# Tile order of the attention matmuls on TensorE, and the waits on `added` that guard residual reads and reuse of the accumulator banks

A Trainium2 kernel in raw Bass, reviewed for correctness before it was run.

## The reference

~~~python
import numpy as np
import jax
import jax.numpy as jnp
def _softmax(x, axis=-1):
    return jax.nn.softmax(x, axis=axis)
def _gelu(x):
    return jax.nn.gelu(x, approximate=True)
def _silu(x):
    return jax.nn.silu(x)
def _sigmoid(x):
    return jax.nn.sigmoid(x)
def _layernorm(x, axis=-1, eps=1e-05):
    m = jnp.mean(x, axis=axis, keepdims=True)
    v = jnp.var(x, axis=axis, keepdims=True)
    return (x - m) / jnp.sqrt(v + eps)
def _scatter_add(tgt, idx, src, axis=0):
    return tgt.at[idx].add(src)
def _segment_sum(src, seg, n):
    return jax.ops.segment_sum(src, seg, n)
kernel_name = 'mk_flamingo_gated_d1_seqx_r4_5ab9d2'
def setup_inputs(seed: int=0):
    np.random.seed(seed)
    _w = jnp.asarray
    def _rec_inputs():
        import jax
        import jax.numpy as jnp
        _rk = jax.random.key(seed)
        x = -0.000125 + 0.9999 * jax.random.normal(jax.random.fold_in(_rk, 1), (2, 512, 1024), jnp.float32)
        _lenS = 512 - jax.random.randint(jax.random.fold_in(_rk, 7), (2,), 0, max(1, 512 // 4) + 1, jnp.int32)
        _lenS2 = 1024 - jax.random.randint(jax.random.fold_in(_rk, 8), (2,), 0, max(1, 1024 // 4) + 1, jnp.int32)
        _ctx_4096P = jax.random.normal(jax.random.fold_in(_rk, 11), (2, 16, 1024), jnp.float32)
        _ctx_4096c = jax.random.dirichlet(jax.random.fold_in(_rk, 511), 0.3 * jnp.ones((16,), jnp.float32), (2, 1024))
        _ctx_4096t = jnp.einsum('bsk,bkd->bsd', _ctx_4096c, _ctx_4096P)
        _ctx_4096t = _ctx_4096t * jax.lax.rsqrt(jnp.mean(jnp.square(_ctx_4096t)) + 1e-12) * 0.953939
        ctx_4096 = -5.72187e-05 + 0.999849 * (_ctx_4096t + 0.3 * jax.random.normal(jax.random.fold_in(_rk, 611), (2, 1024, 1024), jnp.float32))
        _g = jax.random.normal(jax.random.fold_in(_rk, 9001), (2, 1), jnp.float32)
        _g = jnp.sign(_g) * jnp.maximum(jnp.abs(_g), 1.0) + (_g == 0) * 1.0
        g_xattn = _g[0]
        g_ffn = _g[1]
        return (x, ctx_4096, g_xattn, g_ffn)
    x, ctx_4096, g_xattn, g_ffn = _rec_inputs()
    def _L0_xattn_setup():
        import jax, jax.numpy as jnp
        import numpy as np
        QMIN = 0.0
        QMAX = 255.0
        def fake_quant(x, scale, zp):
            s = scale.reshape(())
            z = zp.reshape(())
            q = jnp.clip(jnp.round(x / s + z), QMIN, QMAX)
            return (q - z) * s
        key = jax.random.key(seed)
        k1, k2 = jax.random.split(key)
        B, M, K, N = (4, 512, 1024, 1024)
        x1 = jax.random.normal(k1, (B, M, K), dtype=jnp.float32)
        x2 = jax.random.normal(k2, (B, K, N), dtype=jnp.float32)
        x1_scale = jnp.full((1,), 8.0 / 255.0, dtype=jnp.float32)
        x1_zp = jnp.full((1,), 128.0, dtype=jnp.float32)
        x2_scale = jnp.full((1,), 8.0 / 255.0, dtype=jnp.float32)
        x2_zp = jnp.full((1,), 128.0, dtype=jnp.float32)
        return {'x1': x1, 'x2': x2, 'x1_scale': x1_scale, 'x1_zp': x1_zp, 'x2_scale': x2_scale, 'x2_zp': x2_zp}
    _L0_xattn_all = _L0_xattn_setup()
    _L0_xattn_in = {k: v for k, v in _L0_xattn_all.items() if k in ('x1_scale', 'x1_zp', 'x2_scale', 'x2_zp')}
    del _L0_xattn_all
    def _L0_ffn_setup():
        import jax, jax.numpy as jnp
        import numpy as np
        def sparsemax(z):
            E = z.shape[-1]
            z_sorted = -jnp.sort(-z, axis=-1)
            z_cum = jnp.cumsum(z_sorted, axis=-1)
            k = jnp.arange(1, E + 1, dtype=z.dtype)
            support = 1.0 + k * z_sorted > z_cum
            k_z = jnp.sum(support, axis=-1, keepdims=True)
            tau_sum = jnp.take_along_axis(z_cum, k_z.astype(jnp.int32) - 1, axis=-1)
            tau = (tau_sum - 1.0) / k_z.astype(z.dtype)
            return jnp.maximum(z - tau, 0.0)
        key = jax.random.key(seed)
        ks = jax.random.split(key, 6)
        B, S, D_IN, D_OUT, E, R = (8, 512, 1024, 1024, 8, 16)
        x = jax.random.normal(ks[0], (B, S, D_IN), dtype=jnp.float32)
        W_base = jax.random.normal(ks[1], (D_OUT, D_IN), dtype=jnp.float32) * D_IN ** (-0.5)
        b_base = jax.random.normal(ks[2], (D_OUT,), dtype=jnp.float32) * 0.01
        W_router = jax.random.normal(ks[3], (E, D_IN), dtype=jnp.float32) * D_IN ** (-0.5)
        b_router = jnp.zeros((E,), dtype=jnp.float32)
        lora_A = jax.random.normal(ks[4], (E, D_IN, R), dtype=jnp.float32) * D_IN ** (-0.5)
        lora_B = jnp.zeros((E, R, D_OUT), dtype=jnp.float32)
        return {'x': x, 'W_base': W_base, 'b_base': b_base, 'W_router': W_router, 'b_router': b_router, 'lora_A': lora_A, 'lora_B': lora_B}
    _L0_ffn_all = _L0_ffn_setup()
    _L0_ffn_in = {k: v for k, v in _L0_ffn_all.items() if k in ('W_base', 'b_base', 'W_router', 'b_router', 'lora_A', 'lora_B')}
    del _L0_ffn_all
    return {'x': x, 'ctx_4096': ctx_4096, 'g_xattn': g_xattn, 'g_ffn': g_ffn, 'L0_xattn_x1_scale': _L0_xattn_in['x1_scale'], 'L0_xattn_x1_zp': _L0_xattn_in['x1_zp'], 'L0_xattn_x2_scale': _L0_xattn_in['x2_scale'], 'L0_xattn_x2_zp': _L0_xattn_in['x2_zp'], 'L0_ffn_W_base': _L0_ffn_in['W_base'], 'L0_ffn_b_base': _L0_ffn_in['b_base'], 'L0_ffn_W_router': _L0_ffn_in['W_router'], 'L0_ffn_b_router': _L0_ffn_in['b_router'], 'L0_ffn_lora_A': _L0_ffn_in['lora_A'], 'L0_ffn_lora_B': _L0_ffn_in['lora_B']}
def reference(x, ctx_4096, g_xattn, g_ffn, L0_xattn_x1_scale, L0_xattn_x1_zp, L0_xattn_x2_scale, L0_xattn_x2_zp, L0_ffn_W_base, L0_ffn_b_base, L0_ffn_W_router, L0_ffn_b_router, L0_ffn_lora_A, L0_ffn_lora_B):
    import jax
    import jax.numpy as jnp
    def _L0_xattn_ref(x1, x2, x1_scale, x1_zp, x2_scale, x2_zp):
        import jax, jax.numpy as jnp
        import numpy as np
        QMIN = 0.0
        QMAX = 255.0
        def fake_quant(x, scale, zp):
            s = scale.reshape(())
            z = zp.reshape(())
            q = jnp.clip(jnp.round(x / s + z), QMIN, QMAX)
            return (q - z) * s
        q1 = fake_quant(x1, x1_scale, x1_zp)
        q2 = fake_quant(x2, x2_scale, x2_zp)
        return jnp.matmul(q1, q2)
    def _L0_ffn_ref(x, W_base, b_base, W_router, b_router, lora_A, lora_B):
        import jax, jax.numpy as jnp
        import numpy as np
        def sparsemax(z):
            E = z.shape[-1]
            z_sorted = -jnp.sort(-z, axis=-1)
            z_cum = jnp.cumsum(z_sorted, axis=-1)
            k = jnp.arange(1, E + 1, dtype=z.dtype)
            support = 1.0 + k * z_sorted > z_cum
            k_z = jnp.sum(support, axis=-1, keepdims=True)
            tau_sum = jnp.take_along_axis(z_cum, k_z.astype(jnp.int32) - 1, axis=-1)
            tau = (tau_sum - 1.0) / k_z.astype(z.dtype)
            return jnp.maximum(z - tau, 0.0)
        base_out = jnp.einsum('bsd,od->bso', x, W_base) + b_base
        logits = jnp.einsum('bsd,ed->bse', x, W_router) + b_router
        weights = sparsemax(logits)
        h = jnp.einsum('bsd,edr->bser', x, lora_A)
        expert_out = jnp.einsum('bser,bse,ero->bso', h, weights, lora_B)
        return base_out + expert_out
    x = x + jnp.tanh(g_xattn[0]) * _L0_xattn_ref(_layernorm(x, axis=-1), ctx_4096, L0_xattn_x1_scale, L0_xattn_x1_zp, L0_xattn_x2_scale, L0_xattn_x2_zp)
    x = x + jnp.tanh(g_ffn[0]) * _L0_ffn_ref(_layernorm(x, axis=-1), L0_ffn_W_base, L0_ffn_b_base, L0_ffn_W_router, L0_ffn_b_router, L0_ffn_lora_A, L0_ffn_lora_B)
    return x
_drawn_inputs = setup_inputs
def setup_inputs(seed=0):
    import zlib
    import numpy as np
    out = dict(_drawn_inputs(seed))
    spreads = {'L0_ffn_b_router': (0.0, 0.8), 'L0_ffn_lora_B': (0.0, 0.572)}
    factors = {'L0_ffn_b_base': 64.0, 'L0_ffn_W_router': 4.44, 'L0_ffn_lora_A': 4.023}
    for name, (base, spread) in spreads.items():
        noise = np.random.default_rng([zlib.crc32(name.encode()), seed]).standard_normal(out[name].shape)
        drawn = base * np.exp(spread * noise) if base else spread * noise
        out[name] = jnp.asarray(drawn.astype(out[name].dtype))
    for name, factor in factors.items():
        out[name] = (out[name] * factor).astype(out[name].dtype)
    return out
~~~

## The kernel before

This version failed with a data race:

~~~text
PsumBankConflict: PSUM bank conflict (core 0): DVE READ(acc10) and the earlier PE WRITE(acc10) both use PSUM bank 3, partitions 0-31, and nothing orders them: the earlier instruction is PE instruction #76 and engine DVE is only synchronized with PE instructions through #63. Two engines may not access one 2048-byte PSUM bank within the same 32-partition quadrant at the same time, reads included and whether or not their bytes overlap (here partitions 0-127 on PE and 0-127 on DVE): the bank is one single-ported RAM per partition and the hardware does not arbitrate. On trn2 the NEFF runs to completion and NRT reports TRAINIUM_NC_ERROR_TYPE_PSUM_COLLISION (NRT_EXEC_COMPLETED_WITH_ERR, code 1004), a colliding read can return corrupted data and a colliding Activation or DVE write is mostly dropped; measured for every pairing of a PE write, an Activation read or write and a DVE read or write in one block, clean across quadrants and across banks. Order the two with a semaphore wait, or put them on different banks. (neuron-cc's scheduler fences such pairs, in a pass concourse does not run; Tile serializes the accesses to each PSUM bank.)
Prior Instruction I-998 :  PE Matmult out=[dt.float32@acc10_set:[[512, 128], [1, 512]]] in=[dt.float16@ctxq_set+3072:[[16384, 128], [1, 512]], dt.float16@qT_set+1408:[[2048, 128], [1, 128]]] start_tensor_calc=False stop_tensor_calc=False tile_size=(128, 128) tile_position=(0, 0) 
[cut]
~~~

~~~python
import concourse.bass as bass
from concourse import mybir
from contextlib import ExitStack
FP32 = mybir.dt.float32
FP32R = mybir.dt.float32r
FP16 = mybir.dt.float16
UINT8 = mybir.dt.uint8
INT32 = mybir.dt.int32
ALU = mybir.AluOpType
ACT = mybir.ActivationFunctionType
AX = mybir.AxisListType
P = 128
HALF = 512
EPS = 1e-5
MID = 128.0
N_SCALARS = 6
RING = 6
def flamingo_layer(nc, x, ctx, scalars, weights, b_base, lora_b, out):
    B, S, D = x.shape
    KC = D // P
    TILES = B * S // P
    TPB = S // P
    PAIRS = TILES // 2
    NH = D // HALF
    WC = weights.shape[1]
    ARW = WC - D
    ER = lora_b.shape[0]
    E = ARW - ER
    R = ER // E
    WIDE = 400
    CUTS = [0, WC - 2 * WIDE, WC - WIDE, WC]
    G = len(CUTS) - 1
    FIRST, SECOND, THIRD = range(G)
    HWT_AT = HALF - P
    assert CUTS[1] <= HWT_AT and ARW < CUTS[1]
    def group_cols(g):
        at = max(CUTS[g], ARW)
        return slice(at - ARW, CUTS[g + 1] - ARW), slice(at - CUTS[g], CUTS[g + 1] - CUTS[g])
    x_rows = x.rearrange("b (t p) d -> p (b t) d", p=P)
    out_rows = out.rearrange("b (t p) d -> p (b t) d", p=P)
    ctx_rows = ctx.rearrange("b (k p) n -> p b k n", p=P)
    w_rows = weights.rearrange("(k p) c -> p k c", p=P)
    KP = KC // 2
    items = [("ctx", b, k) for b in range(B) for k in range(KC)]
    items += [("w", g, kp) for g in (FIRST, SECOND) for kp in range(KP)]
    items += [("lb", 0, 0)] + [("w", THIRD, kp) for kp in range(KP)]
    FIRST_W = B * KC
    N_W = len(items) - FIRST_W
    BY_VECTOR = KP + 2
    with ExitStack() as stack:
        def sb(name, shape, dt):
            return stack.enter_context(nc.sbuf_tensor(name, shape, dt))
        def pb(name, shape, dt):
            return stack.enter_context(nc.psum_tensor(name, shape, dt))
        def sem(name):
            return stack.enter_context(nc.semaphore(name))
        xs = sb("xs", [P, TILES, D], FP32)
        ring = sb("ring", [P, RING, D], FP32)
        ctx_u8 = sb("ctx_u8", [P, 2, D], UINT8)
        ctxq = sb("ctxq", [P, B, KC, D], FP16)
        q_u8 = sb("q_u8", [P, 2, D], UINT8)
        q_16 = sb("q_16", [P, 2, D], FP16)
        qT = sb("qT", [P, 2, KC, P], FP16)
        col_term = sb("col_term", [P, B, D], FP32)
        w_hi = sb("w_hi", [P, KC, WC], FP32R)
        w_lo = sb("w_lo", [P, KC, WC], FP32R)
        lb_hi = sb("lb_hi", [P, D], FP32R)
        lb_lo = sb("lb_lo", [P, D], FP32R)
        xT_hi = sb("xT_hi", [P, 2, KC, P], FP32R)
        xT_lo = sb("xT_lo", [P, 2, KC, P], FP32R)
        hwT_hi = sb("hwT_hi", [P, P], FP32R)
        hwT_lo = sb("hwT_lo", [P, P], FP32R)
        late = ctxq[:, 0, :, :].rearrange("p k n -> p (k n)").bitcast(FP32)
        xn = late[:, 0:2 * D].rearrange("p (i d) -> p i d", i=2)
        bias = late[:, 2 * D:3 * D]
        hw = late[:, 3 * D:3 * D + ER]
        ident16 = sb("ident16", [P, P], FP16)
        ident32 = sb("ident32", [P, P], FP32)
        ones16 = sb("ones16", [P, P], FP16)
        sc = sb("sc", [P, N_SCALARS + E], FP32)
        cc = sb("cc", [P, 12], FP32)
        th = sb("th", [P, 2], FP32)
        inv_k = sb("inv_k", [P, E], FP32)
        ones_e = sb("ones_e", [P, E], FP32)
        rowsum = sb("rowsum", [P, TILES], FP32)
        row_term = sb("row_term", [P, TILES], FP32)
        stats = sb("stats", [P, 2, NH, 6], FP32)
        mv = sb("mv", [P, 2, 2], FP32)
        var_e = sb("var_e", [P, 2], FP32)
        rs = sb("rs", [P, 2], FP32)
        sd = sb("sd", [P, 2], FP32)
        qa = sb("qa", [P, 2, 2], FP32)
        qm = sb("qm", [P, 2, 2], FP32)
        stats2 = sb("stats2", [P, 2, NH, 6], FP32)
        mv2 = sb("mv2", [P, 2, 2], FP32)
        var2 = sb("var2", [P, 2], FP32)
        rs2 = sb("rs2", [P, 2], FP32)
        minus_half = sb("minus_half", [P, 2], FP32)
        lg = sb("lg", [P, E], FP32)
        lg_sorted = sb("lg_sorted", [P, E], FP32)
        cum = sb("cum", [P, E], FP32)
        cand = sb("cand", [P, E], FP32)
        tau = sb("tau", [P, 1], FP32)
        ew = sb("ew", [P, E], FP32)
        S1, Z1, S2, Z2 = (sc[:, i:i + 1] for i in range(4))
        b_router = sc[:, N_SCALARS:N_SCALARS + E]
        INV1, INV2, NZS1, C, D1, D2, CD1, CD2, NKZ1, SS = (cc[:, i:i + 1] for i in range(10))
        TX, TF = th[:, 0:1], th[:, 1:2]
        acc = [[pb(f"acc{s}{n}", [P, HALF], FP32) for n in range(G)] for s in range(2)]
        xbank = [pb(f"xbank{n}", [P, HALF], FP32) for n in range(NH)]
        qbank = acc[0][2][:, :].bitcast(FP16).rearrange("p (k c) -> p k c", c=P)
        def first_bank(t):
            bank = acc[t % 2][FIRST]
            return bank[:, 0:ER], bank[:, ER:ARW], bank[:, HWT_AT:HWT_AT + P]
        small_in = sem("small_in")
        x_in = [sem(f"x_in{p}") for p in range(PAIRS)]
        ring_in = [sem(f"ring_in{s}") for s in range(RING)]
        tanh_ready = sem("tanh_ready")
        consts_ready = sem("consts_ready")
        ident_zero = sem("ident_zero")
        ident_ready = sem("ident_ready")
        bias_ready = sem("bias_ready")
        vec = sem("vec")
        ctx_rounded = [sem("ctx_rounded0"), sem("ctx_rounded1")]
        ctx_ready = sem("ctx_ready")
        q_rounded = sem("q_rounded")
        q16_ready = sem("q16_ready")
        q_turned = sem("q_turned")
        qT_ready = sem("qT_ready")
        attn_half = sem("attn_half")
        added = sem("added")
        colsum_done = sem("colsum_done")
        col_ready = sem("col_ready")
        w_hi_done = sem("w_hi_done")
        w_lo_done = [sem("w_lo_done_v"), sem("w_lo_done_g")]
        moments = sem("moments")
        q_scale = sem("q_scale")
        rows_ready = sem("rows_ready")
        moments2 = sem("moments2")
        rs2_ready = sem("rs2_ready")
        gp = sem("gp")
        xn_ready = sem("xn_ready")
        biased = sem("biased")
        x_turned = sem("x_turned")
        xT_hi_done = sem("xT_hi_done")
        xT_lo_done = sem("xT_lo_done")
        first_done = sem("first_done")
        hw_ready = sem("hw_ready")
        hw_turned = sem("hw_turned")
        hwT_hi_done = sem("hwT_hi_done")
        hwT_lo_done = sem("hwT_lo_done")
        layer_part = sem("layer_part")
        stored = sem("stored")
        block = stack.enter_context(nc.Block())
        def ring_ready(eng, i):
            eng.wait_ge(ring_in[i % RING], 16 * (i // RING + 1))
        def low_ready(eng, i):
            n = i - FIRST_W + 1
            eng.wait_ge(w_lo_done[0], min(n, BY_VECTOR))
            if n > BY_VECTOR:
                eng.wait_ge(w_lo_done[1], n - BY_VECTOR)
        def ring_part(i):
            kind, g, _ = items[i]
            slot = ring[:, i % RING, :]
            if kind == "w":
                width = CUTS[g + 1] - CUTS[g]
                return slot[:, 0:2 * width].rearrange("p (k c) -> p k c", c=width)
            return slot
        def split_out(i):
            kind, g, kp = items[i]
            if kind == "lb":
                return lb_hi[:, :], lb_lo[:, :]
            at = (slice(None), slice(2 * kp, 2 * kp + 2), slice(CUTS[g], CUTS[g + 1]))
            return w_hi[at], w_lo[at]
        LB_ITEM = FIRST_W + 2 * KP
        def w_item(g, kp):
            return FIRST_W + g * KP + kp + (g == THIRD)
        X_AFTER = {2: 1, KC + 1: 2, KC + 5: 3}
        @block.sync
        def _(sp):
            sp.dma_start(sc[:, :], scalars).then_inc(small_in, 16)
            sp.dma_start(xs[:, 0:2, :], x_rows[:, 0:2, :]).then_inc(x_in[0], 16)
            for i, (kind, a, b) in enumerate(items):
                j = i - RING
                if j >= FIRST_W:
                    low_ready(sp, j)
                elif j >= 0:
                    sp.wait_ge(ctx_rounded[j // KC], j % KC + 1)
                if kind == "ctx":
                    src = ctx_rows[:, a, b, :]
                elif kind == "lb":
                    src = lora_b
                else:
                    src = w_rows[:, 2 * b:2 * b + 2, CUTS[a]:CUTS[a + 1]]
                sp.dma_start(ring_part(i), src).then_inc(ring_in[i % RING], 16)
                if i in X_AFTER:
                    p = X_AFTER[i]
                    sp.dma_start(xs[:, 2 * p:2 * p + 2, :], x_rows[:, 2 * p:2 * p + 2, :]).then_inc(x_in[p], 16)
                if i == FIRST_W + KP:
                    sp.wait_ge(attn_half, NH * TPB)
                    sp.dma_start(bias[:, :], b_base.partition_broadcast(P)).then_inc(small_in, 16)
            (c1, _), (c2, _), (c3, _) = (group_cols(g) for g in range(G))
            early, late_cols = slice(c1.start, c2.stop), c3
            for t in range(TILES):
                for cols, n in ((early, 2), (late_cols, 3)):
                    sp.wait_ge(added, NH * TILES + G * t + n)
                    sp.dma_start(out_rows[:, t, cols], xs[:, t, cols]).then_inc(stored, 16)
            sp.wait_ge(stored, 16 * TILES * 2)
        @block.gpsimd
        def _(pool):
            pool.memset(ident16[:, :], 0.0).then_inc(ident_zero, 1)
            pool.memset(ident32[:, :], 0.0).then_inc(ident_zero, 1)
            pool.memset(ones16[:, :], 1.0).then_inc(ident_ready, 1)
            pool.wait_ge(ident_zero, 2)
            for m in (ident16, ident32):
                pool.affine_select(out=m[:, :], in_=m[:, :], compare_op=ALU.not_equal, fill=1.0, base=0,
                                   pattern=[[-1, P]], channel_multiplier=1).then_inc(ident_ready, 1)
            pool.memset(minus_half[:, :], -0.5).then_inc(gp, 1)
            step = [1]
            def then_wait(ins):
                step[0] += 1
                ins.then_inc(gp, 1)
                pool.wait_ge(gp, step[0])
            def q_scales(p):
                pool.wait_ge(moments, p + 1)
                then_wait(pool.tensor_scalar(var_e[:, :], mv[:, :, 1], 1.0, EPS, ALU.mult, ALU.add))
                then_wait(pool.tensor_tensor(rs[:, :], var_e[:, :], minus_half[:, :], ALU.pow))
                pool.tensor_scalar(qa[:, p % 2, :], rs[:, :], INV1, 1.0, ALU.mult, ALU.mult)
                then_wait(pool.tensor_tensor(sd[:, :], var_e[:, :], rs[:, :], ALU.mult))
                for i in range(2):
                    ins = pool.tensor_scalar(qm[:, p % 2, i:i + 1], sd[:, i:i + 1], NZS1, mv[:, i, 0:1],
                                             ALU.mult, ALU.add)
                ins.then_inc(q_scale, 1)
            def ctx_to_16(b, k):
                pool.wait_ge(ctx_rounded[b], k + 1)
                pool.tensor_scalar(ctxq[:, b, k, :], ctx_u8[:, k % 2, :], 1.0, -MID, ALU.mult, ALU.add)\
                    .then_inc(ctx_ready, 1)
            def rsqrt2(t):
                i = slice(t % 2, t % 2 + 1)
                pool.wait_ge(moments2, t + 1)
                then_wait(pool.tensor_scalar(var2[:, i], mv2[:, t % 2, 1:2], 1.0, EPS, ALU.mult, ALU.add))
                pool.tensor_tensor(rs2[:, i], var2[:, i], minus_half[:, 0:1], ALU.pow).then_inc(rs2_ready, 1)
            def add_bias(t):
                pool.wait_ge(xn_ready, t + 1)
                pool.tensor_tensor(xs[:, t, :], xs[:, t, :], bias[:, :], ALU.add).then_inc(biased, 1)
            def low_part(i):
                pool.wait_ge(w_hi_done, i - FIRST_W + 1)
                hi, lo = split_out(i)
                pool.tensor_tensor(lo, ring_part(i), hi.bitcast(FP32), ALU.subtract).then_inc(w_lo_done[1], 1)
            pool.wait_ge(consts_ready, 1)
            q_scales(0)
            for k in range(4):
                ctx_to_16(0, k)
            q_scales(1)
            for k in range(4, KC):
                ctx_to_16(0, k)
            for k in range(2):
                ctx_to_16(1, k)
            rsqrt2(0)
            rsqrt2(1)
            for k in range(2, 4):
                ctx_to_16(1, k)
            q_scales(2)
            for k in range(4, KC):
                ctx_to_16(1, k)
            q_scales(3)
            for i in range(FIRST_W + BY_VECTOR, len(items)):
                low_part(i)
            pool.wait_ge(bias_ready, 1)
            for t in range(2):
                add_bias(t)
            for t in range(2, TILES):
                rsqrt2(t)
                add_bias(t)
        @block.scalar
        def _(act):
            act.wait_ge(small_in, 16)
            act.activation(th[:, :], sc[:, 4:6], ACT.Tanh).then_inc(tanh_ready, 1)
            def q_to_16(t):
                act.wait_ge(q_rounded, t + 1)
                if t >= 2:
                    act.wait_ge(q_turned, t - 1)
                act.activation(q_16[:, t % 2, :], q_u8[:, t % 2, :], ACT.Copy,
                               accum_out=rowsum[:, t:t + 1]).then_inc(q16_ready, 1)
            def q_out(t):
                act.wait_ge(q_turned, t + 1)
                if t >= 2:
                    act.wait_ge(attn_half, NH * (t - 1))
                act.activation(qT[:, t % 2, :, :], qbank[:, :, :], ACT.Copy, bias=-MID).then_inc(qT_ready, 1)
            def col_out(b):
                act.wait_ge(colsum_done, b + 1)
                for n in range(NH):
                    act.activation(col_term[:, b, n * HALF:(n + 1) * HALF], xbank[n][:, :], ACT.Copy, scale=CD1)\
                       .then_inc(col_ready, 1)
            def round_ctx(b, k):
                i = b * KC + k
                ring_ready(act, i)
                act.wait_ge(ctx_ready, i - 1)
                act.activation(ctx_u8[:, k % 2, :], ring_part(i), ACT.Identity, bias=Z2, scale=INV2)\
                   .then_inc(ctx_rounded[b], 1)
            def high_part(i):
                hi, _ = split_out(i)
                ring_ready(act, i)
                act.activation(hi, ring_part(i), ACT.Copy).then_inc(w_hi_done, 1)
            act.wait_ge(consts_ready, 1)
            q_to_16(0)
            q_to_16(1)
            q_out(0)
            q_out(1)
            q_to_16(2)
            q_to_16(3)
            col_out(0)
            q_out(2)
            for k in range(KC // 2):
                round_ctx(1, k)
            q_out(3)
            for k in range(KC // 2, KC):
                round_ctx(1, k)
            for t in (4, 5):
                q_to_16(t)
            for t in (4, 5):
                q_out(t)
            q_to_16(6)
            q_to_16(7)
            col_out(1)
            q_out(6)
            for i in range(FIRST_W, FIRST_W + 3):
                high_part(i)
            q_out(7)
            def xT_high(t):
                for n in range(NH):
                    act.wait_ge(x_turned, NH * t + n + 1)
                    act.activation(xT_hi[:, t % 2, n * 4:(n + 1) * 4, :],
                                   xbank[n][:, :].rearrange("p (k c) -> p k c", c=P), ACT.Copy)\
                       .then_inc(xT_hi_done, 1)
            def hwT_high(t):
                act.wait_ge(hw_turned, t + 1)
                act.activation(hwT_hi[:, :], first_bank(t)[2], ACT.Copy).then_inc(hwT_hi_done, 1)
            xT_high(0)
            for i in range(FIRST_W + 3, len(items)):
                high_part(i)
            for t in range(TILES):
                hwT_high(t)
                if t + 1 < TILES:
                    xT_high(t + 1)
        @block.vector
        def _(dve):
            step = [0]
            def then_wait(ins):
                step[0] += 1
                ins.then_inc(vec, 1)
                dve.wait_ge(vec, step[0])
            for e in range(E):
                dve.memset(inv_k[:, e:e + 1], 1.0 / (e + 1))
            dve.memset(ones_e[:, :], 1.0)
            dve.wait_ge(small_in, 16)
            dve.wait_ge(tanh_ready, 1)
            dve.reciprocal(INV1, S1)
            dve.reciprocal(INV2, S2)
            dve.scalar_tensor_tensor(NZS1, Z1, -1.0, S1, ALU.mult, ALU.mult)
            dve.tensor_scalar(D1, Z1, -1.0, MID, ALU.mult, ALU.add)
            dve.tensor_scalar(D2, Z2, -1.0, MID, ALU.mult, ALU.add)
            dve.tensor_scalar(NKZ1, Z1, -float(D), None, ALU.mult)
            then_wait(dve.tensor_tensor(SS, S1, S2, ALU.mult))
            then_wait(dve.tensor_tensor(C, SS, TX, ALU.mult))
            dve.tensor_tensor(CD1, C, D1, ALU.mult)
            then_wait(dve.tensor_tensor(CD2, C, D2, ALU.mult))
            dve.tensor_copy(tau[:, :], CD2).then_inc(consts_ready, 1)
            def pair_moments(p):
                dve.wait_ge(x_in[p], 16)
                for i in range(2):
                    for n in range(NH):
                        ins = dve.bn_stats(stats[:, i, n, :], xs[:, 2 * p + i, n * HALF:(n + 1) * HALF])
                then_wait(ins)
                if p:
                    dve.wait_ge(q_scale, p)
                for i in range(2):
                    ins = dve.bn_aggr(mv[:, i, :], stats[:, i, :, :].rearrange("p n s -> p (n s)"))
                ins.then_inc(moments, 1)
            def quantise(p):
                dve.wait_ge(q_scale, p + 1)
                for i in range(2):
                    t = 2 * p + i
                    if t >= 2:
                        dve.wait_ge(q16_ready, t - 1)
                    dve.tensor_scalar(q_u8[:, i, :], xs[:, t, :], qm[:, p % 2, i:i + 1], qa[:, p % 2, i:i + 1],
                                      ALU.subtract, ALU.mult).then_inc(q_rounded, 1)
            def round_ctx(k):
                ring_ready(dve, k)
                if k >= 2:
                    dve.wait_ge(ctx_ready, k - 1)
                dve.tensor_scalar(ctx_u8[:, k % 2, :], ring_part(k), INV2, Z2, ALU.mult, ALU.add)\
                   .then_inc(ctx_rounded[0], 1)
            def add_attention(t):
                for n in range(NH):
                    cols = slice(n * HALF, (n + 1) * HALF)
                    dve.wait_ge(attn_half, NH * t + n + 1)
                    dve.scalar_tensor_tensor(xs[:, t, cols], acc[t % 2][n][:, :], C, xs[:, t, cols],
                                             ALU.mult, ALU.add).then_inc(added, 1)
            def row_terms(b):
                ts = slice(b * TPB, (b + 1) * TPB)
                dve.wait_ge(q16_ready, (b + 1) * TPB)
                dve.tensor_scalar(row_term[:, ts], rowsum[:, ts], NKZ1, CD2, ALU.add, ALU.mult).then_inc(rows_ready, 1)
            def norm_moments(t):
                b = t // TPB
                dve.wait_ge(col_ready, NH * (b + 1))
                dve.wait_ge(rows_ready, b + 1)
                then_wait(dve.scalar_tensor_tensor(xs[:, t, :], xs[:, t, :], row_term[:, t:t + 1],
                                                   col_term[:, b, :], ALU.add, ALU.add))
                for n in range(NH):
                    ins = dve.bn_stats(stats2[:, t % 2, n, :], xs[:, t, n * HALF:(n + 1) * HALF])
                then_wait(ins)
                dve.bn_aggr(mv2[:, t % 2, :], stats2[:, t % 2, :, :].rearrange("p n s -> p (n s)")).then_inc(moments2, 1)
            def normalise(t):
                dve.wait_ge(rs2_ready, t + 1)
                if t >= 2:
                    dve.wait_ge(x_turned, NH * (t - 1))
                else:
                    dve.wait_ge(attn_half, NH * TPB)
                dve.tensor_scalar(xn[:, t % 2, :], xs[:, t, :], mv2[:, t % 2, 0:1], rs2[:, t % 2:t % 2 + 1],
                                  ALU.subtract, ALU.mult).then_inc(xn_ready, 1)
            def low_part(i):
                dve.wait_ge(w_hi_done, i - FIRST_W + 1)
                hi, lo = split_out(i)
                dve.tensor_tensor(lo, ring_part(i), hi.bitcast(FP32), ALU.subtract).then_inc(w_lo_done[0], 1)
            def xT_low(t):
                for n in range(NH):
                    dve.wait_ge(xT_hi_done, NH * t + n + 1)
                    dve.tensor_tensor(xT_lo[:, t % 2, n * 4:(n + 1) * 4, :],
                                      xbank[n][:, :].rearrange("p (k c) -> p k c", c=P),
                                      xT_hi[:, t % 2, n * 4:(n + 1) * 4, :].bitcast(FP32), ALU.subtract)\
                       .then_inc(xT_lo_done, 1)
            def route(t):
                h_psum, lg_psum, _ = first_bank(t)
                dve.wait_ge(first_done, t + 1)
                then_wait(dve.tensor_tensor(lg[:, :], lg_psum, b_router, ALU.add))
                then_wait(dve.max(lg_sorted[:, :], lg[:, :]))
                then_wait(dve.tensor_tensor_scan(cum[:, :], ones_e[:, :], lg_sorted[:, :], -1.0,
                                                 ALU.mult, ALU.add))
                then_wait(dve.tensor_tensor(cand[:, :], cum[:, :], inv_k[:, :], ALU.mult))
                then_wait(dve.reduce_max(tau[:, :], cand[:, :], AX.X))
                then_wait(dve.tensor_scalar(ew[:, :], lg[:, :], tau[:, 0:1], 0.0, ALU.subtract, ALU.max))
                dve.tensor_tensor(hw[:, :].rearrange("p (e r) -> p e r", r=R),
                                  h_psum.rearrange("p (e r) -> p e r", r=R),
                                  ew[:, :].unsqueeze(2).to_broadcast([P, E, R]), ALU.mult).then_inc(hw_ready, 1)
            def hwT_low(t):
                dve.wait_ge(hwT_hi_done, t + 1)
                dve.tensor_tensor(hwT_lo[:, :], first_bank(t)[2], hwT_hi[:, :].bitcast(FP32), ALU.subtract)\
                   .then_inc(hwT_lo_done, 1)
            def add_layer(t, g, nth):
                cols, at = group_cols(g)
                dve.wait_ge(layer_part, G * t + nth)
                dve.scalar_tensor_tensor(xs[:, t, cols], acc[t % 2][g][:, at], TF, xs[:, t, cols],
                                         ALU.mult, ALU.add).then_inc(added, 1)
            pair_moments(0)
            for k in range(2):
                round_ctx(k)
            quantise(0)
            round_ctx(2)
            pair_moments(1)
            for k in range(3, 6):
                round_ctx(k)
            quantise(1)
            for k in range(6, KC):
                round_ctx(k)
            row_terms(0)
            add_attention(0)
            add_attention(1)
            norm_moments(0)
            norm_moments(1)
            add_attention(2)
            add_attention(3)
            normalise(0)
            normalise(1)
            pair_moments(2)
            quantise(2)
            pair_moments(3)
            quantise(3)
            row_terms(1)
            add_attention(4)
            add_attention(5)
            for i in range(FIRST_W, FIRST_W + 2):
                low_part(i)
            xT_low(0)
            for i in range(FIRST_W + 2, FIRST_W + 4):
                low_part(i)
            add_attention(6)
            for i in range(FIRST_W + 4, FIRST_W + BY_VECTOR):
                low_part(i)
            add_attention(7)
            dve.wait_ge(small_in, 32)
            dve.tensor_scalar(bias[:, :], bias[:, :], TF, None, ALU.mult).then_inc(bias_ready, 1)
            for t in range(TILES):
                route(t)
                hwT_low(t)
                if t + 2 < TILES:
                    norm_moments(t + 2)
                dve.wait_ge(biased, t + 1)
                add_layer(t, SECOND, 1)
                add_layer(t, FIRST, 2)
                if t + 1 < TILES:
                    xT_low(t + 1)
                if t + 2 < TILES:
                    normalise(t + 2)
                add_layer(t, THIRD, 3)
        @block.tensor
        def _(pe):
            pe.wait_ge(ident_ready, 3)
            def turn_q(t):
                pe.wait_ge(q16_ready, t + 1)
                if t:
                    pe.wait_ge(qT_ready, t)
                for k in range(KC):
                    ins = pe.transpose(qbank[:, k, :], q_16[:, t % 2, k * P:(k + 1) * P], ident16[:, :])
                ins.then_inc(q_turned, 1)
            def attend(t, n, k):
                return pe.matmul(acc[t % 2][n][:, :], qT[:, t % 2, k, :],
                                 ctxq[:, t // TPB, k, n * HALF:(n + 1) * HALF], start=(k == 0), stop=(k == KC - 1))
            def attend_first(b):
                t0 = b * TPB
                pe.wait_ge(qT_ready, t0 + 1)
                if b:
                    pe.wait_ge(added, NH * t0)
                    pe.wait_ge(col_ready, NH * b)
                for k in range(KC):
                    pe.wait_ge(ctx_ready, b * KC + k + 1)
                    for n in range(NH):
                        col = pe.matmul(xbank[n][:, :], ones16[:, :], ctxq[:, b, k, n * HALF:(n + 1) * HALF],
                                        start=(k == 0), stop=(k == KC - 1))
                    if k == KC - 1:
                        col.then_inc(colsum_done, 1)
                    for t in (t0, t0 + 1):
                        if k == 0 and t > t0:
                            pe.wait_ge(qT_ready, t + 1)
                        for n in range(NH):
                            ins = attend(t, n, k)
                            if k == KC - 1:
                                ins.then_inc(attn_half, 1)
            def attend_tile(t):
                pe.wait_ge(qT_ready, t + 1)
                pe.wait_ge(added, NH * (t - 1))
                for n in range(NH):
                    for k in range(KC):
                        ins = attend(t, n, k)
                    ins.then_inc(attn_half, 1)
            def turn_x(t):
                pe.wait_ge(xn_ready, t + 1)
                if t:
                    pe.wait_ge(xT_lo_done, NH * t)
                else:
                    pe.wait_ge(col_ready, NH * B)
                for k in range(KC):
                    ins = pe.transpose(xbank[k // 4][:, k % 4 * P:(k % 4 + 1) * P],
                                       xn[:, t % 2, k * P:(k + 1) * P], ident32[:, :])
                    if k % 4 == 3:
                        ins.then_inc(x_turned, 1)
            def layer(t, g, ks):
                cols = slice(CUTS[g], CUTS[g + 1])
                for k in ks:
                    if t == 0 and k % 2 == 0:
                        low_ready(pe, w_item(g, k // 2))
                    xh, xl = xT_hi[:, t % 2, k, :], xT_lo[:, t % 2, k, :]
                    for a, (l, r) in enumerate(((xl, w_hi), (xh, w_lo), (xh, w_hi))):
                        ins = pe.matmul(acc[t % 2][g][:, 0:CUTS[g + 1] - CUTS[g]], l, r[:, k, cols],
                                        start=(k == 0 and a == 0), stop=(k == KC - 1 and a == 2))
                return ins
            def experts(t, g):
                cols, at = group_cols(g)
                for l, r in ((hwT_lo, lb_hi), (hwT_hi, lb_lo), (hwT_hi, lb_hi)):
                    ins = pe.matmul(acc[t % 2][g][:, at], l[:, :], r[:, cols], start=False, stop=True,
                                    skip_group_check=True)
                ins.then_inc(layer_part, 1)
            turn_q(0)
            turn_q(1)
            attend_first(0)
            turn_q(2)
            attend_tile(1)
            turn_q(3)
            attend_tile(2)
            turn_q(4)
            attend_tile(3)
            turn_q(5)
            attend_first(1)
            turn_q(6)
            attend_tile(5)
            turn_q(7)
            turn_x(0)
            attend_tile(6)
            attend_tile(7)
            for t in range(TILES):
                if t == 0:
                    pe.wait_ge(added, NH * (TILES - 1))
                    pe.wait_ge(qT_ready, TILES)
                else:
                    pe.wait_ge(added, NH * TILES + G * (t - 1) - (G if t > 1 else 0) if t > 1 else NH * TILES)
                pe.wait_ge(xT_lo_done, NH * (t + 1))
                layer(t, FIRST, range(KC)).then_inc(first_done, 1)
                layer(t, SECOND, range(KC - 2))
                pe.wait_ge(hw_ready, t + 1)
                pe.matmul(first_bank(t)[2], hw, ident32[:, :], is_transpose=True, start=False, stop=True,
                          skip_group_check=True).then_inc(hw_turned, 1)
                layer(t, SECOND, range(KC - 2, KC))
                pe.wait_ge(hwT_lo_done, t + 1)
                if t == 0:
                    low_ready(pe, LB_ITEM)
                experts(t, SECOND)
                experts(t, FIRST)
                if t + 1 < TILES:
                    turn_x(t + 1)
                layer(t, THIRD, range(KC))
                experts(t, THIRD)
def kernel(x, ctx_4096, g_xattn, g_ffn, L0_xattn_x1_scale, L0_xattn_x1_zp, L0_xattn_x2_scale, L0_xattn_x2_zp,
           L0_ffn_W_base, L0_ffn_b_base, L0_ffn_W_router, L0_ffn_b_router, L0_ffn_lora_A, L0_ffn_lora_B):
    import numpy as np
    import concourse.bacc as bacc
    from concourse.bass_utils import run_bass_kernel_spmd
    x = np.asarray(x)
    w_base, router = np.asarray(L0_ffn_W_base), np.asarray(L0_ffn_W_router)
    lora_a, lora_b = np.asarray(L0_ffn_lora_A), np.asarray(L0_ffn_lora_B)
    d_in = w_base.shape[1]
    scalars = np.concatenate([np.asarray(a).reshape(-1) for a in (
        L0_xattn_x1_scale, L0_xattn_x1_zp, L0_xattn_x2_scale, L0_xattn_x2_zp, g_xattn, g_ffn, L0_ffn_b_router)])
    arrays = {
        "x": x,
        "ctx": np.asarray(ctx_4096),
        "scalars": np.tile(scalars, (128, 1)),
        "weights": np.ascontiguousarray(np.concatenate(
            [lora_a.transpose(1, 0, 2).reshape(d_in, -1), router.T, w_base.T], axis=1)),
        "b_base": np.asarray(L0_ffn_b_base),
        "lora_b": np.ascontiguousarray(lora_b.reshape(-1, lora_b.shape[-1])),
    }
    nc = bacc.Bacc("TRN2", target_bir_lowering=False, num_devices=1)
    args = [nc.dram_tensor(f"in_{name}", a.shape, mybir.dt.from_np(a.dtype), kind="ExternalInput").ap()
            for name, a in arrays.items()]
    out = nc.dram_tensor("out_y", x.shape, mybir.dt.from_np(x.dtype), kind="ExternalOutput").ap()
    flamingo_layer(nc, *args, out)
    r = run_bass_kernel_spmd(nc, [{f"in_{name}": a for name, a in arrays.items()}], core_ids=[0])
    return r.results[0]["out_y"]
~~~

## The change

The kernel computes a gated cross-attention layer with fake-quantised operands, followed by a gated feed-forward layer with sparsemax-routed LoRA experts, using hand-placed semaphores on all engines. This revision lets `attend_first` cover the first two tiles of each batch and `attend_tile` only the remaining two, so each tile is accumulated once and `attn_half` counts two per tile in tile order. `norm_moments` now waits for its tile's attention adds before it reads the residual. The layer loop waits until all three column groups of the tile two back have been added before it writes that tile's banks again.

~~~diff
--- before.py
+++ after.py
@@ -404,8 +404,9 @@
             def norm_moments(t):
                 b = t // TPB
                 dve.wait_ge(col_ready, NH * (b + 1))
                 dve.wait_ge(rows_ready, b + 1)
+                dve.wait_ge(added, NH * (t + 1))
                 then_wait(dve.scalar_tensor_tensor(xs[:, t, :], xs[:, t, :], row_term[:, t:t + 1],
                                                    col_term[:, b, :], ALU.add, ALU.add))
                 for n in range(NH):
                     ins = dve.bn_stats(stats2[:, t % 2, n, :], xs[:, t, n * HALF:(n + 1) * HALF])
@@ -573,17 +574,15 @@
             turn_q(0)
             turn_q(1)
             attend_first(0)
             turn_q(2)
-            attend_tile(1)
             turn_q(3)
             attend_tile(2)
+            attend_tile(3)
             turn_q(4)
-            attend_tile(3)
             turn_q(5)
             attend_first(1)
             turn_q(6)
-            attend_tile(5)
             turn_q(7)
             turn_x(0)
             attend_tile(6)
             attend_tile(7)
@@ -591,9 +590,9 @@
                 if t == 0:
                     pe.wait_ge(added, NH * (TILES - 1))
                     pe.wait_ge(qT_ready, TILES)
                 else:
-                    pe.wait_ge(added, NH * TILES + G * (t - 1) - (G if t > 1 else 0) if t > 1 else NH * TILES)
+                    pe.wait_ge(added, NH * TILES + G * (t - 1))
                 pe.wait_ge(xT_lo_done, NH * (t + 1))
                 layer(t, FIRST, range(KC)).then_inc(first_done, 1)
                 layer(t, SECOND, range(KC - 2))
                 pe.wait_ge(hw_ready, t + 1)
~~~

## The check

The check is the build for the chip, then a run in the instruction-level simulator with its race detector on. The run must end, and the outputs must be finite and agree with the reference within bounds. The ways it can end:

A. it passes
B. a data race: two accesses to the same memory (SBUF, PSUM or DRAM) that nothing orders, a PSUM bank conflict among them
C. a semaphore race: a wait that different increments can meet, or an increment or clear that is not ordered with a wait and can change what the wait sees
D. deadlock or hang: instructions wait on each other for ever, whether the build finds the cycle, the simulator stops, or the run times out
E. NaN or inf turns up in an output or on the way
F. wrong values: finite, but they differ from the reference by more than the check allows
G. a read of memory that was never written or still holds another tile's data, or an access out of bounds
H. the build refuses the kernel: no space, an operand or instruction that the hardware rules do not allow, or a check of the builder such as low-precision accumulation
I. the chip stops the program with an error

## The review, before the run

Sizes: TILES=8, TPB=4, NH=2, KC=8, G=3, CUTS=[0,360,760,1160], 29 ring items, BY_VECTOR=6. PSUM is fully used: six `acc` banks and two `xbank`, with `qbank` aliasing `acc[0][2]`.

**Attention banks.** TensorE now runs tiles 0 and 1, 2, 3, then 4 and 5, 6, 7, each once.
- `attn_half` ends at 16, and tile t owns counts 2t+1 and 2t+2. This matches `dve.wait_ge(attn_half, NH * t + n + 1)`.
- Reuse is guarded by `pe.wait_ge(added, NH * (t - 1))`: tile 2 needs 2, tile 3 needs 4, tile 6 needs 10, tile 7 needs 12. Each is the full add of tile t-2.
- `attend_first(1)` waits for `added` 8 and `col_ready` 2.
- The rewrite of `acc10` under DVE's read is gone.

**Deadlock from the new order (the place that deserves least trust).**
- `turn_q(3)` needs `qT_ready` 3. `q_out(2)` needs `attn_half` 2, which `attend_first(0)` supplies.
- `attend_tile(3)` needs `q_out(3)`, which follows `round_ctx(1,0..3)` on ScalarE. The last of these needs `ctx_ready` 10, and Pool converts that chunk before `rsqrt2(0)`.
- `turn_q(4)` needs `quantise(2)`, behind `normalise(0)`, which waits for `attn_half` 8. `attend_tile(3)` now precedes `turn_q(4)`, so 8 is reachable.
- Pool's `rsqrt2(0)` and `rsqrt2(1)` need `norm_moments(0)` and `norm_moments(1)`, which need only `col_out(0)`, `row_terms(0)` and adds already issued.
- `q_scales(2)` needs `pair_moments(2)`. ScalarE's `round_ctx(1,6)` waits on it through `ctx_ready` 13, and nothing earlier depends on that chunk.
- `turn_q(7)` needs `q_out(6)`, which needs `col_out(1)` and `attn_half` 10. Both come from `attend_first(1)`.

**`late` alias on `ctxq[:, 0]`.** The bias DMA and `normalise(0/1)` wait for `attn_half` 8. With no tile repeated, this now means every batch-0 read has finished. `hw` is written later, on DVE.

**Layer loop.** `NH * TILES + G * (t - 1)` gives 16 at t=1 and 19 at t=2. The latter is the third add of tile 0, so all three banks of parity 0 are free. At t=0, `added` 14 covers tile 6 and `qT_ready` 8 frees `qbank`. DVE iteration t-2 reaches its THIRD add without anything from TensorE iteration t, so there is no cycle.

**FIRST bank.** `start=True` at k=0 clears the written-bits of the whole bank, so the `hw` transpose with `start=False` overwrites columns 384:512, as the Trainium skill's PSUM page describes. `hw_ready` orders it after `route`'s reads. `hwT_hi_done` and `hwT_lo_done` order the ScalarE read, the DVE read and `experts` in turn.

**`xbank`, `xT`, `xn`.** `turn_x(t)` waits for `xT_lo_done` 2t, and `turn_x(0)` waits for `col_ready` 4. `normalise(t)` waits for `x_turned` 2(t-1). Overwriting `xT_hi` follows `turn_x(t+2)`, which TensorE issues after `layer(t, THIRD)`.

**`xs`.** The new `dve.wait_ge(added, NH * (t + 1))` closes the same-engine read after write; those adds are already issued, so it cannot block. Bias goes in after `xn_ready` and before `biased`. Output DMAs wait for 16+3t+2 or 16+3t+3 and read matching columns.

**Ring and weights.** Slot reuse waits on `ctx_rounded` or `low_ready`. Item 28 needs Pool's first low part. `LB_ITEM`=24 needs counts 6 and 3. All are reached.

**Semaphores.** Each compute semaphore has one incrementing engine. The second `small_in` DMA is issued after all uses of 16. `stored` is waited on only at its total, 256.

**Numerics.** Offset terms expand correctly with `NKZ1`, `CD1` and `CD2`. Integer products stay within 2^24. Tau as the maximum of (cum-1)/k is sparsemax. Three-product hi/lo matmuls protect routing. What remains is reliance on the uint8 conversion rounding and saturating; the change does not touch it.

Instructions and shapes are otherwise those of a version that reached simulation, so a build refusal is unlikely.

A 82%, B 6%, C 1%, D 3%, E 1%, F 5%, G 1%, H 1%, I 0%

Forecast: A

## The result

The version passed the check.

## Why

The earlier failure decides the first point. The error names a TensorE write of `acc10` as PE instruction #76, with DVE synchronised only through #63.

Count only TensorE's matmuls and transposes, from 1. `turn_q(0)` and `turn_q(1)` take 1–16, and `attend_first(0)` takes 17–64 at six per k. `turn_q(2)` takes 65–72, so `attend_tile(1)` starts at 73. Then #76 is that call's n=0, k=3 matmul. The printed operands agree: `ctxq_set+3072` is batch 0, k=3, n=0, and `qT_set+1408` is slot 1, k=3.

#63 is tile 1's last n=0 matmul inside `attend_first(0)`, the third `attn_half` increment. That is what `add_attention(1)` waits for first. So the old code accumulated tile 1 a second time while DVE read the first result. Its guard was `pe.wait_ge(added, NH * (t - 1))`, which at t=1 waits for 0.

With the repeats of tiles 1 and 5 gone, `attn_half` ends at 16 and tile t owns counts 2t+1 and 2t+2. Four kinds of wait rely on that:

- `add_attention` takes each half at `NH * t + n + 1`.
- `q_out(t)` reuses a `qT` slot at `NH * (t - 1)`, the end of tile t-2.
- `normalise(0)` and `normalise(1)` overwrite part of `ctxq[:, 0]` through `late` at `NH * TPB` = 8. That now means tiles 0–3 are finished. In the old count, 8 came after `attend_tile(2)`, before tile 3 had read its context.
- The bias DMA waits for the same 8.

Moving `turn_q(4)` behind `attend_tile(3)` is the other half of the repair. Suppose the repeat of tile 1 were dropped and the old order kept (not run). TensorE would stand at `turn_q(4)`, with `attend_tile(3)` later in its code, and `attn_half` at 6. DVE would stand at `add_attention(3)`, waiting for 7, with `normalise(0)` and its wait for 8, then `quantise(2)`, later in its code. `turn_q(4)` waits for `q16_ready` 5, which needs `quantise(2)`, so neither could move.

Bank reuse holds by `added`. Tiles 2, 3, 6 and 7 wait for 2, 4, 10 and 12, the end of tile t-2. `attend_first(1)` waits for 8. `layer(0, …)` waits for 14 and for `qT_ready` 8, since `qbank` is `acc[0][2]`.

In the layer loop, `NH * TILES + G * (t - 1)` is 16 at t=1, the last attention add, and from t=2 on (19 there) the last add of tile t-2. This edit seems stricter than needed. The old value at t=2 was 16, but the next line, `pe.wait_ge(xT_lo_done, NH * (t + 1))`, needs `xT_low(t)`. DVE issues that after `add_layer(t-2, THIRD)`. The evidence does not show that the old formula failed.

The new `dve.wait_ge(added, NH * (t + 1))` in `norm_moments` orders the residual read after that tile's own adds. Those adds are always earlier in DVE's code, so it cannot wait for ever. No run shows whether the detector would have objected without it.

The FIRST bank carries logits, expert activations and the turned `hw`. `hw_ready`, `hw_turned`, `hwT_hi_done` and `hwT_lo_done` pass it from engine to engine, one at a time. Its `start=False` transpose overwrites because k=0 cleared the whole bank's written-bits, as the Trainium skill's PSUM page states for a group's first matmul.

The pass confirms the values within the bounds. It does not show how much margin there is.

## On a chip

The code leans on how a float converts to `UINT8` in `q_u8` and `ctx_u8` (rounding and saturation) and on how exact the `FP32R` high and low products are; nothing shown says that the chip does the same as the simulator there. On the bank hazard, the tool message says that the chip would finish and report code 1004 with possibly corrupted reads, so the ordering matters there too, but no chip run is shown.

## The review in hindsight

The forecast was right. The deciding step was recounting `attn_half` under the new order: "ends at 16, and tile t owns counts 2t+1 and 2t+2". From there the accumulator, `qT` and `late` guards could each be checked with a number.

The second useful step was following `turn_q(4)` through `quantise(2)` to the wait for 8 in `normalise(0)`, and seeing that `attend_tile(3)` now stands before it. That is one place where the reorder itself could have hung; `add_attention(3)`, earlier in DVE's code than `normalise(0)`, already waits for 7 and then 8.

It left two things unsaid: that earlier wait for 7, and a point in the layer loop. It checked the new layer-loop value but did not notice that `xT_lo_done` already orders TensorE behind tile t-2's last add, so that edit is probably not what separates pass from fail. This does not affect the verdict.

## What to carry to other kernels

When work is done twice on one engine, the waits on its counter for values past the repeat change meaning; after removing the repeat, assign each count to a tile again and recheck every wait on that semaphore. Then trace the new order for cycles, because a surplus increment may have been what let another engine move on. A guard such as `NH * (t - 1)` is empty at t=1, so look at the smallest trip of each reuse wait.
